# A change to a kernel

A Trainium2 kernel in raw Bass. Each change is traced through the code before it is run; then its result is given, and at the end why.

## The inputs

From the reference program:

~~~python
kernel_name = 'mk_perceiver_d1_seqx_r2_a373e8'
~~~

The reference program's inputs, by name, type and shape:

~~~text
x: float32 [8, 64, 512]
ctx_1024: float32 [8, 1601, 512]
mask_BxS2_if0: int32 [8, 1601]
L0_xattn_Wk: float32 [512, 512]
L0_xattn_bk: float32 [512]
L0_xattn_Wv: float32 [512, 512]
L0_xattn_bv: float32 [512]
L0_xattn_Wq: float32 [512, 512]
L0_xattn_bq: float32 [512]
L0_xattn_Woff: float32 [80, 512]
L0_xattn_boff: float32 [80]
L0_xattn_Wo: float32 [512, 512]
L0_xattn_bo: float32 [512]
L0_attn_log_A: float32 [512]
L0_attn_W_B: float32 [512, 512]
L0_attn_b_B: float32 [512]
L0_attn_W_C: float32 [512, 512]
L0_attn_b_C: float32 [512]
L0_attn_W_D: float32 [512, 512]
L0_attn_b_D: float32 [512]
L0_attn_log_dt: float32 [1]
L0_ffn_router_weight: float32 [16, 512]
L0_ffn_router_bias: float32 [16]
L0_ffn_w_gate: float32 [16, 256, 512]
L0_ffn_w_up: float32 [16, 256, 512]
L0_ffn_w_down: float32 [16, 512, 256]
~~~

## The kernel

This version passes the check below. Parts that the changes do not touch are left out, as marked.

~~~python
from contextlib import ExitStack
import numpy as np
import concourse.bass as bass
from concourse import mybir
P = 128
B, S, D, M = 8, 64, 512, 1601
T = B * S
NT = T // P
KC = D // P
H, NK = 16, 5
HD = D // H
NB = 13
DEAD = 32
E, I = 16, 256
# ... lines 15 to 18 left out
AX = mybir.AxisListType
F32 = mybir.dt.float32
F16 = mybir.dt.float16
I32 = mybir.dt.int32
C_BOFF, C_REF, C_BQ, C_BB, C_LOGA, C_DT, C_VLD, C_NEGP, C_N = 0, 2, 4, 8, 12, 16, 17, 18, 19
INPUTS = [
# ... lines 25 to 32 stand in the diff
    ("tokc", (P, 5), F32), ("wgu", (E, P, KC, 2 * I), F32), ("wdn", (E, P, 2, D), F32),
]
class Queue:
    def __init__(self, sem):
        self.sem, self.n, self.at, self.items, self.last = sem, 0, {}, [], None
    def do(self, fn, mark=None, wait=()):
        if mark:
            self.n += 1
            self.at[mark] = self.n
            self.last = mark
        self.items.append((fn, mark, wait))
def emit(q, eng, queues, dsem):
    seen = {}
    for fn, mark, wait in q.items:
        for w in wait:
            who, what = w.split(".", 1)
            sem, value = (dsem[what], 16) if who == "d" else (queues[who].sem, queues[who].at[what])
            if seen.get((who, what) if who == "d" else who, 0) < value:
                seen[(who, what) if who == "d" else who] = value
                eng.wait_ge(sem, value)
        ins = fn()
        if mark:
            ins.then_inc(q.sem, 1)
def program(nc, io, out):
    with ExitStack() as ctx:
        def sb(name, shape, dt=F32):
            return ctx.enter_context(nc.sbuf_tensor(name, shape, dt))
        def sem(name):
            return ctx.enter_context(nc.semaphore(name))
        acc_r = sb("acc_r", [P, 20480])
        kv_r = sb("kv_r", [P, 8192])
        wkv_r = sb("wkv_r", [P, 4096])
# ... lines 65 to 68 left out
        rp = sb("rp", [104, 2 * T], F16)
        bkv = sb("bkv", [P, 2 * D])
        sel = sb("sel", [104, 40], F16)
        cols = sb("cols", [P, C_N])
# ... lines 73 to 79 stand in the diff
        small = sb("small", [P, 64])
        flagi = sb("flagi", [1, 1], I32)
# ... lines 82 to 85 left out
        comb = sb("comb", [P, NT, E])
        tokc = sb("tokc", [P, 5])
        cnt = sb("cnt", [1, E], I32)
        rows8 = sb("rows8", [P, 8], I32)
        psum = ctx.enter_context(nc.psum_tensor("psum", [P, 8, 512], F32))
        def bank(i):
            return psum[:, i, :]
        acc = acc_r[:, :].rearrange("p (u c) -> p u c", c=320)
        kv = kv_r[:, :].rearrange("p (b e) -> p b e", b=B)
        wkv = wkv_r[:, :].rearrange("p (k e) -> p k e", k=KC)
        ctxt = ctx_r[:, :].rearrange("p (b k m) -> p b k m", b=B, k=KC)
        qm = qm_r[:, :].rearrange("p (t n) -> p t n", t=8)
        hat = w_r[:, :].rearrange("p (s r n) -> p s r n", s=2, r=10)
# ... lines 99 to 101 left out
            return part(base, off, 2048).rearrange("p (k n) -> p k n", k=4)
        xa, xna, xta, wq, qpt = (tile4(acc_r, 2048 * i) for i in range(5))
# ... lines 104 to 111 stand in the diff
        sm = w_r[:, 704:768]
# ... lines 113 to 119 stand in the diff
        wd = tile4(w_r, 2048)
        xn2, xt2, bu, coef, xs, xn3, xt3 = (tile4(acc_r, 2048 * i) for i in range(7))
        abar = small[:, 0:4]
        dtc = small[:, 4:5]
        rw = w_r[:, 0:KC * E].rearrange("p (k e) -> p k e", k=KC)
        xh = acc_r[:, 0:1024].bitcast(F16).rearrange("p (m d) -> p m d", m=NT)
# ... lines 126 to 134 stand in the diff
        hidt = w_r[:, 1024:1280]
        rh = w_r[:, 1280:1408].bitcast(F16).rearrange("p (m e c) -> p m e c", m=NT, e=E)
        posm = w_r[:, 1408:1472]
        selc = w_r[:, 1472:1552].rearrange("p (m e) -> p m e", m=5)
        lst = w_r[:, 1552:1556]
        pad = w_r[:, 1556:1557]
        wcol = w_r[:, 1557:1558]
        NW = 4
        wbufs = [kv_r[:, 0:3072], kv_r[:, 3072:6144], acc_r[:, 14336:17408], acc_r[:, 17408:20480]]
        rt = [acc_r[:, 4096 + 1024 * i:5120 + 1024 * i] for i in range(4)]
        Q = {k: Queue(sem("s_" + k)) for k in "vapsg"}
        V, A, PE, SP, GP = Q["v"], Q["a"], Q["p"], Q["s"], Q["g"]
        dsem = {}
        ve, ae, pe, sp, gp = nc.vector, nc.scalar, nc.tensor, nc.sync, nc.gpsimd
        s_out = sem("s_out")
        def load(name, dst, src, wait=()):
            dsem[name] = sem("d_" + name)
            SP.do(lambda: sp.dma_start(dst, src).then_inc(dsem[name], 16), wait=wait)
        auto = [0]
        def v(fn, mark=None, wait=()):
            if mark is None:
                auto[0] += 1
                mark = f"auto{auto[0]}"
            own = ("v." + V.last,) if V.last else ()
# ... lines 159 to 165 stand in the diff
        load("woff", woff, io["woff"])
        load("mask", mk[:, :, :], io["mask"])
        load("loc", loct, io["loc"].broadcast_to([104, T]))
        load("ctx0", ctxt, io["ctx"][0])
# ... lines 170 to 182 stand in the diff
            A.do(lambda: ae.activation(rstd[:, :], rstd[:, :], ACT.Sqrt), f"{tag}.sd", (f"v.{tag}.var",))
            v(lambda: ve.reciprocal(rstd[:, :], rstd[:, :]), f"{tag}.rs", (f"a.{tag}.sd",))
            for m in range(NT):
                vi(lambda m=m: ve.tensor_scalar(dst[:, m, :], src[:, m, :], st2[:, m, 0:1], rstd[:, m:m + 1],
                                                ALU.subtract, ALU.mult), f"{tag}.xn{m}", (f"v.{tag}.rs",))
        def transposed(tag, src, dst, base, wait):
            for k in range(KC):
                for m in range(NT):
                    PE.do(lambda k=k, m=m: pe.transpose(psum[:, base + k, m * P:(m + 1) * P],
                                                        src[:, m, k * P:(k + 1) * P], ident[:, :]),
# ... lines 193 to 216 stand in the diff
        for g in range(2):
            product(bank(g), lambda k, g=g: woff[:, k, g, :], lambda k: qpt[:, k, :], KC, f"off{g}",
# ... lines 219 to 225 stand in the diff
                    f"kv{j}", ("d.ctx0", "d.wkv", f"v.q{j}" if j < 4 else f"v.kv{j - 4}"))
        def kv_evac(j):
# ... lines 228 to 237 left out
        def pstep(fn, mark=None, wait=()):
            steps.append((fn, mark, wait))
# ... lines 240 to 273 left out
        pstep(lambda: ve.tensor_tensor(rp[64:104, :], t1[64:104, :], rp[64:104, :], ALU.subtract), "rp")
# ... lines 275 to 287 left out
        v(lambda: ve.tensor_scalar(flagi[0:1, :], small[0:1, 33:34], 63.5, None, ALU.is_gt), "flag")
# ... lines 289 to 323 left out
                                    qm[:, t, b * S:(b + 1) * S].unsqueeze(1).broadcast_to([P, NK, S]), ALU.mult)
        def pe_spread(n, c):
# ... lines 326 to 337 stand in the diff
                for i, fn in enumerate(fns):
                    PE.do(fn, f"g{y}" if i == 1 else None, w)
        NU = len(units)
# ... lines 341 to 353 stand in the diff
                    b = 4 * half + bb
                    vi(lambda t=t, b=b, y=y: weighed(acc[:, t * 8 + b, :], t, b, 4 + y % 4), f"g{y}",
                       (f"p.g{y}", "a.qm15"))
        g_d, g_kvp, g_kvv, g_rp, g_sp, g_hat, g_low, g_gp, g_gv, g_arr = (
            sem("g_" + n) for n in ("d", "kvp", "kvv", "rp", "sp", "hat", "low", "gp", "gv", "arr"))
        g_go = {e: sem("g_go" + e) for e in "vap"}
        g_all = [g_d, g_kvp, g_kvv, g_rp, g_sp, g_hat, g_low, g_gp, g_gv, g_arr]
        g_ini = sem("g_ini")
        def rest(eng, who, body, first=None, last=None):
            def run():
                val = eng.value_load(flagi[0:1, 0:1], min_val=0, max_val=1)
                with eng.If(val):
                    if first:
                        first()
                    with eng.Fori(1, NB) as j:
                        body(j)
                        if who != "s":
                            eng.sem_inc(g_arr, 1)
                            eng.wait_ge(g_go[who], 1)
                            eng.sem_clear(g_go[who])
                        else:
                            eng.wait_ge(g_arr, 3)
                            for s in g_all:
                                eng.sem_clear(s)
                            for s in g_go.values():
                                eng.sem_inc(s, 1)
            return run
        def rest_sp(j):
            sp.dma_start(ctx_r[:, :], io["ctx"].rearrange("j p b k m -> j p (b k m)")[bass.DynSlice(j, 1), :, :]
                         .rearrange("a p n -> (a p) n")).then_inc(g_d, 16)
            sp.dma_start(vcol[:, :], io["vld"][bass.DynSlice(j, 1), :, :].rearrange("a p n -> (a p) n")).then_inc(g_d, 16)
# ... lines 385 to 426 left out
        def rest_p(j):
# ... lines 428 to 438 left out
            for n in range(NU):
                t, half = units[n]
                for c in range(3):
# ... lines 442 to 446 left out
                    mm.then_inc(g_sp, 1)
                pe.wait_ge(g_low, 3 * n + 3)
                for bb in range(4):
# ... lines 450 to 454 left out
                    mm.then_inc(g_gp, 1)
        first_done = ("v.g63", "p.g63", "v.flag")
        SP.do(rest(sp, "s", rest_sp), wait=first_done)
        V.do(rest(ve, "v", rest_v, first=rest_v_first), wait=first_done)
        A.do(rest(ae, "a", rest_a), wait=first_done)
        PE.do(rest(pe, "p", rest_p), wait=first_done)
# ... lines 461 to 466 left out
        load("wb", wb, io["wb"], free)
# ... lines 468 to 483 stand in the diff
        v(lambda: ve.tensor_reduce(sm, qk(ex), AX.X, ALU.add), None, ("a.ex",))
        v(lambda: ve.reciprocal(rc, sm))
        v(lambda: ve.tensor_scalar(rc, rc, -0.5, None, ALU.mult))
# ... lines 487 to 513 stand in the diff
        v(lambda: ve.tensor_scalar(abar, abar, dtc, -1.0, ALU.mult, ALU.mult), "adt", ("a.dt", "a.ea"))
        A.do(lambda: ae.activation(abar, abar, ACT.Exp), "abar", ("v.adt",))
        for k in range(KC):
            v(lambda k=k: ve.tensor_copy(coef[:, k, :], abar[:, k:k + 1].broadcast_to([P, T])), None, ("a.abar",))
# ... lines 518 to 524 stand in the diff
              f"xs{m}")
# ... lines 526 to 528 left out
        for m in range(NT):
            for i in range(2 * KC):
                lhs, w, k = (xt2, wd, i) if i < KC else (xs, wc, i - KC)
                PE.do(lambda m=m, i=i, lhs=lhs, w=w, k=k: pe.matmul(
# ... lines 533 to 546 stand in the diff
        prs = s0[:, 128:144 + 80]
# ... lines 548 to 557 left out
        pr = s0[:, 128:224].rearrange("p (g j) -> p g j", j=6)
# ... lines 559 to 587 left out
        v(lambda: ve.memset(selc[:, 0, :], 0.0), None, ("p.y3", "p.bu3", "v.xs3"))
# ... lines 589 to 594 stand in the diff
        PE.do(lambda: pe.matmul(psum[:, 5, 0:E], ones[:, :], sel0, start=True, stop=True), "before")
# ... lines 596 to 598 left out
        v(lambda: ve.tensor_copy(cnt[0:1, :], psum[0:1, 5, 0:E]), "cnt")
# ... lines 600 to 604 left out
        v(lambda: ve.tensor_tensor(comb[:, :, :], m3e, wsum.unsqueeze(2).broadcast_to([P, NT, E]), ALU.mult), "comb")
# ... lines 606 to 782 stand in the diff
            emit(SP, eng, Q, dsem)
        @block.vector
        def _(eng):
            emit(V, eng, Q, dsem)
        @block.scalar
        def _(eng):
            emit(A, eng, Q, dsem)
        @block.tensor
        def _(eng):
            emit(PE, eng, Q, dsem)
        @block.gpsimd
        def _(eng):
            emit(GP, eng, Q, dsem)
def laid_out(a):
# ... lines 797 to 800 left out
    ring = np.zeros((B, NB * P, D), c.dtype)
    ring[:, 0:DEAD] = c[:, M - DEAD:]
    ring[:, DEAD + 1:M + 1] = c[:, :M - DEAD]
    ctx = ring.reshape(B, NB, P, KC, P).transpose(1, 4, 0, 3, 2)
# ... lines 805 to 812 stand in the diff
    for g in range(2):
# ... lines 814 to 826 left out
    vld = ((row != DEAD) & (row <= M)).astype(f)
    cols[:, C_VLD] = vld[0, :, 0]
    cols[:, C_NEGP] = 64 - p
# ... lines 830 to 846 stand in the diff
    wgu = np.concatenate([wg, wu], 1).transpose(0, 2, 1).reshape(E, KC, P, 2 * I).transpose(0, 2, 1, 3)
    wdn = a["L0_ffn_w_down"].transpose(0, 2, 1).reshape(E, 2, P, D).transpose(0, 2, 1, 3)
    return {
# ... lines 850 to 852 left out
        "loc": np.tile(np.arange(S), B).astype(f)[None], "sel": sel, "zsel": zsel, "bsel": bsel,
# ... lines 854 to 867 left out
    arrays, io = {}, {}
# ... lines 869 to 872 left out
        io[name] = nc.dram_tensor(f"in_{name}", shape, dt, kind="ExternalInput").ap()
# ... lines 874 to 877 left out
~~~

## The check

Each version is built for the chip and then run in the instruction-level simulator with its race detector on. The run must end, and the outputs must be finite and agree with the reference within bounds. A version can fail by a data race, a semaphore race, a deadlock, NaN or inf, wrong values, a read of memory that it has not written, or a refusal by the build. The simulator fills memory that was never written with NaN and refuses most reads of bytes that still belong to an earlier tile.

## Change 1, to the kernel above

~~~diff
--- before.py
+++ after.py
@@ -25,8 +25,8 @@
     ("x", (T, D), F32), ("ctx", (NB, P, B, KC, P), F32), ("mask", (P, B, 13), I32),
     ("wkv", (P, KC, 2 * D), F32), ("bkv", (1, 2 * D), F32), ("wq", (P, KC, D), F32),
     ("woff", (P, KC, 2, 104), F32), ("cols", (P, C_N), F32), ("loc", (1, T), F32),
-    ("sel", (104, 40), F16), ("zsel", (P, 254), F32), ("bsel", (P, 64, P), F16),
-    ("ident", (P, P), F32), ("vld", (NB, P, 1), F32), ("wo", (P, 8, D), F32),
+    ("sel", (104, 40), F16), ("zsel", (P, 2, 254), F32), ("bsel", (P, 32, P), F16),
+    ("ident", (P, P), F32), ("vld", (NB, P, 1), F32), ("wo", (P, 4, D), F32),
     ("rows", (3, D), F32), ("wb", (P, KC, D), F32), ("wc", (P, KC, D), F32),
     ("wd", (P, KC, D), F32), ("rw", (P, KC, E), F32), ("rb", (1, E), F32),
     ("low", (1, 16 + 256), F32), ("ltri", (P, P), F32), ("iota", (1, T), F16),
@@ -73,7 +73,7 @@
         ident = sb("ident", [P, P])
         mk = sb("mk", [P, B, 13], I32)
         ones = sb("ones", [P, P])
-        zsel = sb("zsel", [P, 254])
+        zsel = sb("zsel", [P, 2, 254])
         st6 = sb("st6", [P, NT, 6])
         st2 = sb("st2", [P, NT, 2])
         rstd = sb("rstd", [P, NT])
@@ -104,8 +104,8 @@
         woff = part(acc_r, 10240, KC * 208).rearrange("p (k g c) -> p k g c", k=KC, g=2)
         pos = [acc_r[0:104, 11264 + 1024 * i:12288 + 1024 * i] for i in range(4)]
         loct = acc_r[0:104, 15360:15872]
-        bsel = kv_r[:, 0:4096].bitcast(F16).rearrange("p (u c) -> p u c", c=P)
-        wo = kv_r[:, 4096:8192].rearrange("p (t n) -> p t n", t=8)
+        bsel = kv_r[:, 0:2048].bitcast(F16).rearrange("p (u c) -> p u c", c=P)
+        wo = kv_r[:, 2048:4096].rearrange("p (t n) -> p t n", t=4)
         sc = w_r[:, 0:320]
         ex = w_r[:, 320:640]
         mn = w_r[:, 640:704]
@@ -113,7 +113,7 @@
         rc = w_r[:, 768:832]
         at_hi = w_r[:, 1024:1184].bitcast(F16)
         at_lo = w_r[:, 1184:1344].bitcast(F16)
-        ctxp = wkv_r[:, :].rearrange("p (t n) -> p t n", t=8)
+        ctxp = wkv_r[:, 0:2048].rearrange("p (t n) -> p t n", t=4)
         xr = tile4(ctx_r, 0)
         rowt = ctx_r[:, 2048:2048 + 3 * D].rearrange("p (r n) -> p r n", r=3)
         wb, wc = tile4(qm_r, 0), tile4(qm_r, 2048)
@@ -126,9 +126,11 @@
         xl = acc_r[:, 1024:2048].bitcast(F16).rearrange("p (m d) -> p m d", m=NT)
         iota = acc_r[:, 2048:2304].bitcast(F16)
         picks = [acc_r[:, 2304 + 256 * i:2560 + 256 * i].bitcast(F16).rearrange("p (m s) -> p m s", m=NT)
-                 for i in range(2)]
-        xg = acc_r[:, 3072:3584]
-        ltri = acc_r[:, 3584:3712]
+                 for i in range(4)]
+        xg = acc_r[:, 3328:3840]
+        ltri = acc_r[:, 3840:3968]
+        silu0 = acc_r[:, 8192:9216]
+        hid0 = acc_r[:, 9216:10240].rearrange("p (i n) -> p i n", i=2)
         ys = [acc_r[:, 8192 + 512 * i:8704 + 512 * i] for i in range(4)]
         silu = w_r[:, 512:768]
         hid = w_r[:, 768:1024]
@@ -159,7 +161,8 @@
             V.do(fn, mark, own + tuple(wait))
         def vi(fn, mark, wait=()):
             V.do(fn, mark, wait)
-        load("x", xa, io["x"].rearrange("(m p) d -> p m d", p=P))
+        for m in range(NT):
+            load(f"xin{m}", xa[:, m, :], io["x"].rearrange("(m p) d -> p m d", p=P)[:, m, :])
         load("cols", cols[:, :], io["cols"])
         load("ident", ident[:, :], io["ident"])
         load("wq", wq, io["wq"])
@@ -170,13 +173,13 @@
         load("wkv", wkv, io["wkv"])
         load("bkv", bkv[:, :], io["bkv"].broadcast_to([P, 2 * D]))
         load("sel", sel[:, :], io["sel"])
-        load("zsel", zsel[:, :], io["zsel"])
+        load("zsel", zsel[:, :, :], io["zsel"])
         load("rb", rbt[:, :], io["rb"].broadcast_to([P, E]))
         load("low", lowt[:, :], io["low"].broadcast_to([P, 272]))
         load("tokc", tokc[:, :], io["tokc"])
-        def layernorm(tag, src, dst, wait):
-            for m in range(NT):
-                vi(lambda m=m: ve.bn_stats(st6[:, m, :], src[:, m, :]), f"{tag}.st{m}", wait)
+        def stats(tag, src, m, wait):
+            vi(lambda: ve.bn_stats(st6[:, m, :], src[:, m, :]), f"{tag}.st{m}", wait)
+        def layernorm(tag, src, dst):
             for m in range(NT):
                 vi(lambda m=m: ve.bn_aggr(st2[:, m, :], st6[:, m, :]), f"{tag}.ag{m}", (f"v.{tag}.st{m}",))
             v(lambda: ve.tensor_scalar(rstd[:, :], st2[:, :, 1], EPS, None, ALU.add), f"{tag}.var")
@@ -193,24 +196,29 @@
                           f"{tag}.t{k}" if m == NT - 1 else None,
                           (f"v.{tag}.xn{m}", "d.ident") + tuple(wait))
             for k in range(KC):
-                A.do(lambda k=k: ae.activation(dst[:, k, :], bank(base + k), ACT.Copy), f"{tag}.xt{k}",
-                     (f"p.{tag}.t{k}",))
+                if k % 2:
+                    A.do(lambda k=k: ae.activation(dst[:, k, :], bank(base + k), ACT.Copy), f"{tag}.xt{k}",
+                         (f"p.{tag}.t{k}",))
+                else:
+                    vi(lambda k=k: ve.tensor_copy(dst[:, k, :], bank(base + k)), f"{tag}.xt{k}", (f"p.{tag}.t{k}",))
         def product(banks, lhs, rhs, n, mark, wait=(), rows=P, cols_=D):
             for k in range(n):
                 PE.do(lambda k=k: pe.matmul(banks[0:rows, 0:cols_], lhs(k), rhs(k), start=(k == 0), stop=(k == n - 1)),
                       mark if k == n - 1 else None, wait if k == 0 else ())
         vi(lambda: ve.memset(ones[:, :], 1.0), "ones")
-        layernorm("l1", xa, xna, ("d.x",))
+        for m in range(NT):
+            stats("l1", xa, m, (f"d.xin{m}",))
+        layernorm("l1", xa, xna)
         transposed("l1", xna, xta, 0, ())
         vi(lambda: ve.memset(qm_r[:, :], 1.0), "qm1")
         for m in range(4):
             product(bank(4 + m), lambda k, m=m: wq[:, k, m * P:(m + 1) * P], lambda k: xta[:, k, :], KC, f"q{m}",
-                    ("d.wq", "a.l1.xt3"))
+                    ("d.wq", "a.l1.xt3", "v.l1.xt2"))
             vi(lambda m=m: ve.tensor_scalar(qpt[:, m, :], bank(4 + m), cols[:, C_BQ + m:C_BQ + m + 1], None, ALU.add),
                f"q{m}", (f"p.q{m}", "d.cols"))
         for h in range(H):
             m, i = h // 4, h % 4
-            lo = 64 * (h % 2)
+            lo = 64 * (h % 2) + 32 * (h // 2 % 2)
             A.do(lambda m=m, i=i, lo=lo, h=h: ae.activation(qm[lo:lo + 32, h // 2, :], qpt[32 * i:32 * i + 32, m, :],
                                                             ACT.Copy),
                  f"qm{h}", (f"v.q{m}", "v.qm1"))
@@ -219,7 +227,7 @@
                     ("d.woff", "v.q3"), rows=104)
         vi(lambda: ve.tensor_reduce(small[:, 8:16], mk[:, :, :], AX.X, ALU.add), "msum", ("d.mask",))
         PE.do(lambda: pe.matmul(psum[:, 2, 0:B], ones[:, :], small[:, 8:16], start=True, stop=True), "msum",
-              ("v.msum", "v.ones", "a.l1.xt2"))
+              ("v.msum", "v.ones", "v.l1.xt2"))
         def kv_proj(j):
             b, half = j // 2, j % 2
             product(bank(4 + j % 4), lambda k: ctxt[:, b, k, :], lambda k: wkv[:, k, half * D:(half + 1) * D], KC,
@@ -326,12 +334,12 @@
             t, half = units[n]
             x = 3 * n + c
             fns = spread(t, half, c, x % 2)
-            w = ("v.pos.rp", "d.sel", "v.flag") + ((f"a.hat{x - 2}",) if x >= 2 else ("a.l1.xt3",))
+            w = ("v.pos.rp", "d.sel", "v.flag") + ((f"a.hat{x - 2}",) if x >= 2 else ("a.l1.xt3", "v.l1.xt2"))
             for i, fn in enumerate(fns):
                 PE.do(fn, f"sp{x}" if i == len(fns) - 1 else None, w)
-        def pe_sample(n):
+        def pe_sample(n, bbs):
             t, half = units[n]
-            for bb in range(4):
+            for bb in bbs:
                 y = 4 * n + bb
                 w = (f"v.low{3 * n + 2}", "v.kv15") + ((f"v.g{y - 4}",) if y >= 4 else ())
                 fns = sampled(t, half, bb, n % 2, 4 + y % 4)
@@ -341,13 +349,15 @@
         for n in range(NU + 1):
             if n < NU:
                 for c in range(3):
+                    if c == 2 and n:
+                        pe_sample(n - 1, (0, 1))
                     pe_spread(n, c)
                     x = 3 * n + c
                     A.do(lambda n=n, c=c, x=x: hat_abs(n % 2, c, x % 2), f"hat{x}",
                          (f"p.sp{x}",) + ((f"p.g{4 * (n - 2) + 3}",) if n >= 2 else ("v.flag",)))
                     vi(lambda n=n, c=c: hat_low(n % 2, c), f"low{x}", (f"a.hat{x}",))
             if n >= 1:
-                pe_sample(n - 1)
+                pe_sample(n - 1, (2, 3) if n < NU else range(4))
                 t, half = units[n - 1]
                 for bb in range(4):
                     y = 4 * (n - 1) + bb
@@ -468,16 +478,23 @@
         load("wc", wc, io["wc"], free)
         load("wd", wd, io["wd"], free)
         for u in range(64):
-            PE.do(lambda u=u: pe.matmul(psum[:, 0, 0:320], zsel[:, 126 - 2 * u:254 - 2 * u], acc[:, u, :],
-                                        start=(u == 0), stop=(u == 63)), "score" if u == 63 else None,
+            PE.do(lambda u=u: pe.matmul(psum[:, 0, 0:320], zsel[:, u // 8 % 2, 126 - 2 * u:254 - 2 * u], acc[:, u, :],
+                                        start=(u == 0), stop=(u == 63)), f"score{u // 16}" if u % 16 == 15 else None,
                   ("v.rest", "d.zsel", "a.hat47"))
+        for j in range(4):
+            for base, q, who in ((0, A, ae), (64, V, ve)):
+                def join(j=j, base=base, who=who):
+                    dst = acc_r[base:base + 32, 5120 * j:5120 * j + 2560]
+                    src = acc_r[base:base + 32, 5120 * j + 2560:5120 * j + 5120]
+                    return who.tensor_copy(dst, src) if who is ve else who.activation(dst, src, ACT.Copy)
+                q.do(join, f"join{j}", (f"p.score{j}",))
         def kq(ap):
             return ap.rearrange("p (k q) -> p k q", k=NK)
         def qk(ap):
             return ap.rearrange("p (k q) -> p q k", k=NK)
         def over_k(ap):
             return ap.unsqueeze(1).broadcast_to([P, NK, S])
-        v(lambda: ve.tensor_copy(sc, psum[:, 0, 0:320]), None, ("p.score",))
+        v(lambda: ve.tensor_copy(sc, psum[:, 0, 0:320]), None, ("p.score3",))
         v(lambda: ve.tensor_reduce(mn, qk(sc), AX.X, ALU.min))
         v(lambda: ve.tensor_tensor(kq(sc), kq(sc), over_k(mn), ALU.subtract), "sc")
         A.do(lambda: ae.activation(ex, sc, ACT.Exp, scale=-0.5 / HD ** 0.5), "ex", ("v.sc",))
@@ -487,27 +504,29 @@
         v(lambda: ve.tensor_tensor(kq(ex), kq(ex), over_k(rc), ALU.mult))
         v(lambda: ve.tensor_copy(at_hi, ex), "ahi")
         v(lambda: ve.tensor_tensor(at_lo, ex, at_hi, ALU.subtract), "at")
-        for u in range(64):
+        for w in range(32):
+            u = 16 * (w // 8) + w % 8
             for i, a in enumerate((at_hi, at_lo)):
-                PE.do(lambda u=u, i=i, a=a: pe.matmul(psum[:, 4 + u % 4, 0:320], bsel[:, u, :], a, start=(i == 0),
-                                                      stop=(i == 1)), f"av{u}" if i else None,
-                      ("v.at", "d.bsel") + ((f"v.av{u - 4}",) if u >= 4 else ()))
-            vi(lambda u=u: ve.tensor_tensor(acc[:, u, :], acc[:, u, :], psum[:, 4 + u % 4, 0:320], ALU.mult),
-               f"av{u}", (f"p.av{u}",))
-            if u % 4 == 3:
-                v(lambda u=u: ve.tensor_reduce(
-                    wkv_r[:, (u - 3) * S:(u + 1) * S].rearrange("p (u q) -> p u q", u=4),
-                    acc[:, u - 3:u + 1, :].rearrange("p u (k q) -> p u q k", k=NK), AX.X, ALU.add), f"ctx{u}")
+                PE.do(lambda w=w, i=i, a=a: pe.matmul(psum[:, 4 + w % 4, 0:320], bsel[:, w, :], a, start=(i == 0),
+                                                      stop=(i == 1)), f"av{w}" if i else None,
+                      ("v.at", "d.bsel") + ((f"v.av{w - 4}",) if w >= 4 else ()))
+            vi(lambda w=w, u=u: ve.tensor_tensor(acc[:, u, :], acc[:, u, :], psum[:, 4 + w % 4, 0:320], ALU.mult),
+               f"av{w}", (f"p.av{w}", "a.join3", "v.join3"))
+            if w % 4 == 3:
+                v(lambda w=w, u=u: ve.tensor_reduce(
+                    wkv_r[:, (w - 3) * S:(w + 1) * S].rearrange("p (u q) -> p u q", u=4),
+                    acc[:, u - 3:u + 1, :].rearrange("p u (k q) -> p u q k", k=NK), AX.X, ALU.add), f"ctx{w}")
         def add_row(r, dst, wait):
             vi(lambda: ve.tensor_tensor(dst, dst, rowt[:, r, :].unsqueeze(1).broadcast_to([P, NT, D]), ALU.add),
                f"row{r}", wait)
         add_row(0, xr, ("d.x2", "d.rows"))
         for m in range(NT):
-            product(bank(m), lambda k, m=m: ctxp[:, k, m * P:(m + 1) * P], lambda k: wo[:, k, :], 8, f"o{m}",
-                    ("v.ctx63", "d.wo", "v.sc"))
+            product(bank(m), lambda k, m=m: ctxp[:, k, m * P:(m + 1) * P], lambda k: wo[:, k, :], 4, f"o{m}",
+                    ("v.ctx31", "d.wo", "v.sc"))
             v(lambda m=m: ve.tensor_tensor(xr[:, m, :], xr[:, m, :], bank(m), ALU.add), f"x1.{m}", (f"p.o{m}",))
-        layernorm("l2", xr, xn2, ("v.x1.3",))
-        transposed("l2", xn2, xt2, 4, ("v.av63",))
+            stats("l2", xr, m, (f"v.x1.{m}",))
+        layernorm("l2", xr, xn2)
+        transposed("l2", xn2, xt2, 4, ("v.av31",))
         v(lambda: None or ve.memset(small[:, 48:49], 0.0))
         A.do(lambda: ae.activation(dtc, cols[:, C_DT:C_DT + 1], ACT.Exp), "dt", ("d.cols",))
         A.do(lambda: ae.activation(abar, cols[:, C_LOGA:C_LOGA + 4], ACT.Exp), "ea", ("v.rest",))
@@ -518,7 +537,7 @@
         v(lambda: ve.memset(coef.rearrange("p k (b t) -> p k b t", b=B)[:, :, :, 0:1], 0.0), "coef")
         for m in range(4):
             product(bank(m), lambda k, m=m: wb[:, k, m * P:(m + 1) * P], lambda k: xt2[:, k, :], KC, f"bu{m}",
-                    ("a.l2.xt3", "d.wb", "v.x1.3"))
+                    ("a.l2.xt3", "v.l2.xt2", "d.wb", "v.x1.3"))
             v(lambda m=m: ve.tensor_scalar(bu[:, m, :], bank(m), cols[:, C_BB + m:C_BB + m + 1], dtc, ALU.add,
                                            ALU.mult), f"bu{m}", (f"p.bu{m}",))
             v(lambda m=m: ve.tensor_tensor_scan(xs[:, m, :], coef[:, m, :], bu[:, m, :], 0.0, ALU.mult, ALU.add),
@@ -533,14 +552,22 @@
                     bank(4 + m), lhs[:, k, m * P:(m + 1) * P], w[:, k, :], start=(i == 0), stop=(i == 7)),
                     f"y{m}" if i == 7 else None, ("d.wd", "d.wc") if i < KC else (f"v.xs{k}",))
             v(lambda m=m: ve.tensor_tensor(xr[:, m, :], xr[:, m, :], bank(4 + m), ALU.add), f"x2.{m}", (f"p.y{m}",))
-        load("rw", rw, io["rw"], ("v.at", "v.ctx63", "p.av63"))
-        layernorm("l3", xr, xn3, ("v.x2.3",))
+            stats("l3", xr, m, (f"v.x2.{m}",))
+        load("rw", rw, io["rw"], ("v.at", "v.ctx31", "p.av31"))
+        layernorm("l3", xr, xn3)
         transposed("l3", xn3, xt3, 0, ("v.bu3",))
+        load("ltri", ltri, io["ltri"], ("p.y3",))
+        load("iota", iota, io["iota"].broadcast_to([P, T]), ("p.y3",))
+        for e in range(NW):
+            w = wbufs[e % NW]
+            wait = ("p.o3", "p.av31") if e < 2 else ("v.ctx31",)
+            load(f"wgu{e}", w[:, 0:2048].rearrange("p (k n) -> p k n", k=KC), io["wgu"][e], wait)
+            load(f"wdn{e}", w[:, 2048:3072].rearrange("p (i n) -> p i n", i=2), io["wdn"][e], wait)
         for m in range(NT):
             for k in range(KC):
                 PE.do(lambda m=m, k=k: pe.matmul(psum[:, 4, m * E:(m + 1) * E], xt3[:, k, m * P:(m + 1) * P],
                                                  rw[:, k, :], start=(k == 0), stop=(k == 3)),
-                      "route" if m == 3 and k == 3 else None, ("a.l3.xt3", "d.rw", "v.x2.3"))
+                      "route" if m == 3 and k == 3 else None, ("a.l3.xt3", "v.l3.xt2", "d.rw", "v.x2.3"))
         s0, s1, s2, s3 = rt
         scr = s0[:, 0:64]
         cho = s0[:, 64:128]
@@ -589,6 +616,18 @@
         for m in range(NT):
             v(lambda m=m: ve.tensor_tensor(selc[:, m + 1, :], selc[:, m, :], m3e[:, m, :], ALU.add),
               "selc" if m == NT - 1 else None)
+        def weights(e):
+            w = wbufs[e % NW]
+            return w[:, 0:2048].rearrange("p (k n) -> p k n", k=KC), w[:, 2048:3072].rearrange("p (i n) -> p i n", i=2)
+        gu0, dn0 = weights(0)
+        for i in range(4):
+            product(bank(i), lambda k, i=i: gu0[:, k, i * P:(i + 1) * P], lambda k: xt3[:, k, :], KC, f"gu0.{i}",
+                    ("d.wgu0", "a.l3.xt3", "v.l3.xt2"))
+        A.do(lambda: ae.activation(silu0, psum[:, 0:2, :].rearrange("p a n -> p (a n)"), ACT.Silu), "si0",
+             ("p.gu0.1", "p.y3"))
+        v(lambda: ve.tensor_tensor(hid0.rearrange("p i n -> p (i n)"), silu0,
+                                   psum[:, 2:4, :].rearrange("p a n -> p (a n)"), ALU.mult), "h0",
+          ("a.si0", "p.gu0.3"))
         PE.do(lambda: pe.matmul(psum[:, 4, 64:128], ltri, msel, start=True, stop=False), None, ("v.selc", "d.ltri"))
         PE.do(lambda: pe.matmul(psum[:, 4, 64:128], ones[:, :], selc[:, 0:4, :].rearrange("p m e -> p (m e)"),
                                 start=False, stop=True))
@@ -606,177 +645,217 @@
         v(lambda: ve.memset(rh[:, :, :, 3:4], 0.0))
         v(lambda: ve.tensor_copy(rh[:, :, :, 0], tokc[:, 0:NT].unsqueeze(2).broadcast_to([P, NT, E])), None,
           ("d.tokc",))
+        for m in range(NT):
+            product(bank((6, 7, 4, 5)[m]), lambda k, m=m: hid0[:, k, m * P:(m + 1) * P], lambda k: dn0[:, k, :], 2,
+                    f"gd0.{m}", ("d.wdn0", "v.h0", "a.scr") + (("v.cnt",) if m >= 2 else ()))
+            vi(lambda m=m: ve.scalar_tensor_tensor(out=xr[:, m, :], in0=bank((6, 7, 4, 5)[m]),
+                                                   scalar=comb[:, m, 0:1], in1=xr[:, m, :], op0=ALU.mult,
+                                                   op1=ALU.add), f"x3.{m}", (f"p.gd0.{m}", "v.comb"))
         v(lambda: ve.tensor_copy(rh[:, :, :, 1], comb[:, :, :]))
         v(lambda: ve.tensor_tensor(rh[:, :, :, 2], comb[:, :, :], rh[:, :, :, 1], ALU.subtract), "rh")
-        pD, pR, pG, pY, vP, vW, vX, vH, aX, aS, aT, aY, gS = (
-            sem("t_" + n) for n in ("pd", "pr", "pg", "py", "vp", "vw", "vx", "vh", "ax", "as", "at", "ay", "gs"))
-        gdma = [[sem(f"t_gd{e}_{i}") for i in range(NT)] for e in range(E)]
-        def weights(e):
-            w = wbufs[e % NW]
-            return w[:, 0:2048].rearrange("p (k n) -> p k n", k=KC), w[:, 2048:3072].rearrange("p (i n) -> p i n", i=2)
-        def tiles(eng, own, per, head, tail):
+        NE = E - 1
+        p_slot, p_turn, p_gate, p_down, v_first, v_pick, v_list, v_xg, v_hid, a_xg, a_silu, a_turn, a_y, g_sum = (
+            sem("t_" + n) for n in ("ps", "pt", "pg", "pd", "vf", "vp", "vl", "vx", "vh", "ax", "as", "at", "ay", "gs"))
+        gdma = [[sem(f"t_gd{e}_{i}") for i in range(NT)] for e in range(NE)]
+        def tiles(eng, own, tile, empty, tail, end):
             def run():
-                n = [eng.value_load(cnt[0:1, e:e + 1], min_val=0, max_val=T) for e in range(E)]
-                head()
-                for e in range(E):
-                    per(e, 0)
+                cnts = [eng.value_load(cnt[0:1, n + 1:n + 2], min_val=0, max_val=T) for n in range(NE)]
+                def before(n, fn):
+                    if n:
+                        with eng.If(cnts[n - 1] > 0):
+                            fn()
+                def skip(n, i):
+                    for s, k, lag in own:
+                        if s is v_pick:
+                            eng.wait_ge(s, 3 * n + max(i - 1, 0))
+                        else:
+                            eng.wait_ge(s, k * (NT * n + i - (lag if i else 0)))
+                    for s, k, lag in own:
+                        eng.sem_inc(s, k * min(NT - i, 3 if s is v_pick else NT))
+                for n in range(NE):
                     def level(i):
                         if i == NT:
-                            tail(e, NT - 1)
+                            tail(n, NT - 1)
                             return
-                        with eng.If(n[e] > P * i):
-                            per(e, i)
+                        with eng.If(cnts[n] > P * i):
+                            tile(n, i, before)
                             level(i + 1)
                         with eng.Else():
-                            tail(e, i - 1)
-                            for s, k, lag in own:
-                                eng.wait_ge(s, k * (4 * e + i - lag))
-                            for s, k, lag in own:
-                                eng.sem_inc(s, k * (NT - i))
-                    level(1)
+                            if i:
+                                tail(n, i - 1)
+                            else:
+                                empty(n, before)
+                            skip(n, i)
+                    level(0)
+                before(NE, end)
             return run
         def none(*_):
             pass
-        def pe_rows(e, i):
-            pe.wait_ge(vH, 4 * e + i)
+        def pe_turn(t):
+            pe.wait_ge(v_hid, t)
             for c in range(2):
                 tr = pe.transpose(psum[:, 2, c * P:(c + 1) * P], hid[:, c * P:(c + 1) * P], ident[:, :])
-            tr.then_inc(pR, 1)
-        def pe_down(e, i, dn):
-            pe.wait_ge(aT, 4 * e + i)
+            tr.then_inc(p_turn, 1)
+        def pe_down(t, n):
+            dn = weights(n + 1)[1]
+            pe.wait_ge(dsem[f"wdn{n + 1}"], 16)
+            pe.wait_ge(a_turn, t)
             for c in range(2):
                 mm = pe.matmul(bank(4), hidt[:, c * P:(c + 1) * P], dn[:, c, :], start=(c == 0), stop=(c == 1))
-            mm.then_inc(pY, 1)
-        def pe_tile(e, i):
-            t = 4 * e + i
-            first = t == 0
-            pk = picks[i % 2]
-            pe.wait_ge(vP, t + 1)
-            pe.wait_ge(vX, t)
-            pe.wait_ge(aX, t)
-            pe.wait_ge(vW, 4 * t)
-            for m in range(NT):
-                pe.matmul(psum[:, 1, 0:4], pk[:, m, :], rh[:, m, e, :], start=(m == 0), stop=(m == NT - 1))
+            mm.then_inc(p_down, 1)
+        def pe_both(n):
+            pe_turn(NT * (n + 1))
+            pe_down(NT * (n + 1), n)
+        def pe_tile(n, i, before):
+            t = NT * n + i
+            if i:
+                pk = picks[i % 2]
+                pe.wait_ge(v_pick, 3 * n + i)
+            else:
+                pk = picks[2 + n % 2]
+                pe.wait_ge(v_first, n + 1)
+            pe.wait_ge(v_xg, t)
+            pe.wait_ge(a_xg, t)
+            pe.wait_ge(v_list, 4 * t)
             for k in range(KC):
                 for j, part_ in enumerate((xh, xl)):
                     for m in range(NT):
-                        mm = pe.matmul(psum[:, 5 * (k // 2), (k % 2) * P:(k % 2 + 1) * P], part_[:, m, k * P:(k + 1) * P], pk[:, m, :],
+                        mm = pe.matmul(psum[:, 5 * (k // 2), (k % 2) * P:(k % 2 + 1) * P],
+                                       part_[:, m, k * P:(k + 1) * P], pk[:, m, :],
                                        start=(j == 0 and m == 0), stop=(j == 1 and m == NT - 1))
-            mm.then_inc(pD, 1)
-            if not first:
-                pe_rows(e, i)
-            gu, _ = weights(e)
+                if k % 2:
+                    mm.then_inc(p_slot, 1)
+            for m in range(NT):
+                mm = pe.matmul(psum[:, 1, 0:4], pk[:, m, :], rh[:, m, n + 1, :], start=(m == 0), stop=(m == NT - 1))
+            mm.then_inc(p_slot, 1)
+            if i:
+                pe_turn(t)
+            else:
+                before(n, lambda: pe_turn(t))
+            gu, _ = weights(n + 1)
+            pe.wait_ge(dsem[f"wgu{n + 1}"], 16)
+            pe.wait_ge(a_xg, t + 1)
+            for k in range(KC):
+                if k == 2:
+                    pe.wait_ge(v_xg, t + 1)
+                mm = pe.matmul(bank(3), xg[:, k * P:(k + 1) * P], gu[:, k, :], start=(k == 0), stop=(k == KC - 1))
+            mm.then_inc(p_gate, 1)
+            if i:
+                pe_down(t, n)
+            else:
+                before(n, lambda: pe_down(t, n - 1))
+        def pick(dst, n, i):
+            for m in range(NT):
+                c = m * E + n + 1
+                op = ve.tensor_scalar(dst[:, m, :], iota[:, i * P:(i + 1) * P], posm[:, c:c + 1], None, ALU.is_equal)
+            return op
+        def pick_first(n):
+            if n < NE:
+                pick(picks[2 + n % 2], n, 0).then_inc(v_first, 1)
+        def v_tile(n, i, before):
+            t = NT * n + i
+            if i:
+                ve.wait_ge(p_slot, 3 * (t - 1))
+                pick(picks[i % 2], n, i).then_inc(v_pick, 1)
+            ve.wait_ge(p_slot, 3 * t + 2)
+            ve.wait_ge(p_gate, t)
+            ve.tensor_copy(xg[:, 256:512], psum[:, 5, 0:256]).then_inc(v_xg, 1)
+            ve.wait_ge(g_sum, max(NT * (n - 1), 0))
+            ve.wait_ge(p_slot, 3 * t + 3)
+            ve.tensor_copy(lst, psum[:, 1, 0:4]).then_inc(v_list, 1)
+            ve.wait_ge(v_list, 4 * t + 1)
+            ve.tensor_tensor(wcol, lst[:, 1:2], lst[:, 2:3], ALU.add).then_inc(v_list, 1)
+            ve.tensor_scalar(pad, lst[:, 0:1], 0.0, tokc[:, 4:5], ALU.is_equal, ALU.mult).then_inc(v_list, 1)
+            ve.wait_ge(v_list, 4 * t + 3)
+            j = 4 * (n % 2) + i
+            ve.scalar_tensor_tensor(out=rows8[:, j:j + 1], in0=lst[:, 0:1], scalar=-1.0, in1=pad, op0=ALU.add,
+                                    op1=ALU.add).then_inc(v_list, 1)
             if i == 0:
-                pe.wait_ge(dsem[f"wgu{e}"], 16)
-            pe.wait_ge(vX, t + 1)
-            pe.wait_ge(aX, t + 1)
-            for k in range(KC):
-                mm = pe.matmul(bank(3), xg[:, k * P:(k + 1) * P], gu[:, k, :], start=(k == 0), stop=(k == KC - 1))
-            mm.then_inc(pG, 1)
-            if not first:
-                before = e if i else e - 1
-                pe.wait_ge(dsem[f"wdn{before}"], 16)
-                pe_down(e, i, weights(before)[1])
-        def pe_end():
-            pe_rows(E, 0)
-            pe.wait_ge(dsem[f"wdn{E - 1}"], 16)
-            pe_down(E, 0, weights(E - 1)[1])
-        def v_tile(e, i):
-            t = 4 * e + i
-            pk = picks[i % 2]
-            ve.wait_ge(pD, max(t - 1, 0) if i else t)
-            for m in range(NT):
-                op = ve.tensor_scalar(pk[:, m, :], iota[:, i * P:(i + 1) * P], posm[:, m * E + e:m * E + e + 1], None,
-                                      ALU.is_equal)
-            op.then_inc(vP, 1)
-            ve.wait_ge(pD, t + 1)
-            ve.wait_ge(pG, t)
-            ve.tensor_copy(xg[:, 256:512], psum[:, 5, 0:256]).then_inc(vX, 1)
-            ve.wait_ge(gS, max(4 * (e - 1), 0))
-            ve.tensor_copy(lst, psum[:, 1, 0:4]).then_inc(vW, 1)
-            ve.wait_ge(vW, 4 * t + 1)
-            ve.tensor_scalar(pad, lst[:, 0:1], 0.0, tokc[:, 4:5], ALU.is_equal, ALU.mult).then_inc(vW, 1)
-            ve.tensor_tensor(wcol, lst[:, 1:2], lst[:, 2:3], ALU.add).then_inc(vW, 1)
-            ve.wait_ge(vW, 4 * t + 3)
-            j = 4 * (e % 2) + i
-            ve.scalar_tensor_tensor(out=rows8[:, j:j + 1], in0=lst[:, 0:1], scalar=-1.0, in1=pad, op0=ALU.add,
-                                    op1=ALU.add).then_inc(vW, 1)
-            ve.wait_ge(aS, t + 1)
-            ve.wait_ge(pR, t)
+                pick_first(n + 1)
+            ve.wait_ge(a_silu, t + 1)
+            ve.wait_ge(p_turn, t)
             ve.scalar_tensor_tensor(out=hid, in0=silu, scalar=wcol, in1=psum[:, 3, 256:512], op0=ALU.mult,
-                                    op1=ALU.mult).then_inc(vH, 1)
-        def a_rows(e, i):
-            ae.wait_ge(pR, 4 * e + i)
-            ae.activation(hidt, psum[:, 2, 0:256], ACT.Copy).then_inc(aT, 1)
-        def a_down(e, i, y, ready):
-            ae.wait_ge(pY, 4 * e + i)
-            ae.wait_ge(gS, ready)
-            ae.activation(y, bank(4), ACT.Copy).then_inc(aY, 1)
-        def a_before(e, i):
+                                    op1=ALU.mult).then_inc(v_hid, 1)
+        def v_empty(n, before):
+            ve.wait_ge(p_slot, 3 * NT * n)
+            pick_first(n + 1)
+        def a_turned(t):
+            ae.wait_ge(p_turn, t)
+            ae.activation(hidt, psum[:, 2, 0:256], ACT.Copy).then_inc(a_turn, 1)
+        def a_down(n, i):
+            ae.wait_ge(p_down, NT * n + i)
             if i == 0:
-                a_down(e, i, ys[2 + (e - 1) % 2], max(4 * (e - 2), 0))
+                y, ready = ys[2 + (n - 1) % 2], max(NT * (n - 2), 0)
             else:
-                a_down(e, i, ys[(i - 1) % 2], 4 * e if i <= 2 else 4 * e + i - 2)
-        def a_tile(e, i):
-            t = 4 * e + i
-            ae.wait_ge(pD, t + 1)
-            ae.wait_ge(pG, t)
-            ae.activation(xg[:, 0:256], psum[:, 0, 0:256], ACT.Copy).then_inc(aX, 1)
-            if t:
-                a_rows(e, i)
-            ae.wait_ge(pG, t + 1)
-            ae.wait_ge(vH, t)
-            ae.activation(silu, psum[:, 3, 0:256], ACT.Silu).then_inc(aS, 1)
-            if t:
-                a_before(e, i)
-        def a_end():
-            a_rows(E, 0)
-            a_before(E, 0)
-        def g_scatter(y, e, i):
-            j = 4 * (e % 2) + i
+                y, ready = ys[(i - 1) % 2], NT * n if i <= 2 else NT * n + i - 2
+            ae.wait_ge(g_sum, ready)
+            ae.activation(y, bank(4), ACT.Copy).then_inc(a_y, 1)
+        def a_both(n):
+            a_turned(NT * (n + 1))
+            a_down(n + 1, 0)
+        def a_tile(n, i, before):
+            t = NT * n + i
+            ae.wait_ge(p_slot, 3 * t + 1)
+            ae.wait_ge(p_gate, t)
+            ae.activation(xg[:, 0:256], psum[:, 0, 0:256], ACT.Copy).then_inc(a_xg, 1)
+            if i:
+                a_turned(t)
+            else:
+                before(n, lambda: a_turned(t))
+            ae.wait_ge(p_gate, t + 1)
+            ae.wait_ge(v_hid, t)
+            ae.activation(silu, psum[:, 3, 0:256], ACT.Silu).then_inc(a_silu, 1)
+            if i:
+                a_down(n, i)
+            else:
+                before(n, lambda: a_down(n, 0))
+        def g_scatter(y, n, i):
+            j = 4 * (n % 2) + i
             gp.indirect_dma_start(out, bass.IndirectOffsetOnAxis(rows8[:, j:j + 1].bitcast(mybir.dt.uint32), 0), y,
                                   None, bounds_check=T + P - 1, oob_is_err=True,
-                                  compute_op=ALU.add).then_inc(gdma[e][i], 16)
-            gp.wait_ge(gdma[e][i], 16)
-            gp.sem_inc(gS, 1)
-        def g_tile(e, i):
+                                  compute_op=ALU.add).then_inc(gdma[n][i], 16)
+            gp.wait_ge(gdma[n][i], 16)
+            gp.sem_inc(g_sum, 1)
+        def g_tile(n, i, before):
             if i:
-                gp.wait_ge(aY, 4 * e + i)
-                gp.wait_ge(vW, 4 * (4 * e + i))
-                g_scatter(ys[(i - 1) % 2], e, i - 1)
-        def g_tail(e, last):
-            gp.wait_ge(aY, 4 * (e + 1))
-            gp.wait_ge(vW, 4 * (4 * e + last + 1))
-            g_scatter(ys[2 + e % 2], e, last)
+                gp.wait_ge(a_y, NT * n + i)
+                gp.wait_ge(v_list, 4 * (NT * n + i))
+                g_scatter(ys[(i - 1) % 2], n, i - 1)
+        def g_tail(n, last):
+            gp.wait_ge(a_y, NT * (n + 1))
+            gp.wait_ge(v_list, 4 * (NT * n + last + 1))
+            g_scatter(ys[2 + n % 2], n, last)
         for m in range(NT):
             SP.do(lambda m=m: sp.dma_start(out.rearrange("(m p) d -> p m d", p=P)[:, m, :], xr[:, m, :])
-                  .then_inc(s_out, 16), wait=(f"v.x2.{m}",))
+                  .then_inc(s_out, 16), wait=(f"v.x3.{m}",))
         SP.do(lambda: sp.dma_start(out.rearrange("(m p) d -> p m d", p=P)[:, NT, :], xr[:, 0, :])
               .then_inc(s_out, 16))
-        load("ltri", ltri, io["ltri"], ("p.y3",))
-        load("iota", iota, io["iota"].broadcast_to([P, T]), ("p.y3",))
-        for e in range(E):
+        for e in range(NW, E):
             w = wbufs[e % NW]
-            wait = () if e >= NW else (("p.o3", "p.av63") if e < 2 else ("v.ctx63",))
-            if e >= NW:
-                SP.do(lambda e=e: sp.wait_ge(pY, 4 * (e - NW + 1)))
-            load(f"wgu{e}", w[:, 0:2048].rearrange("p (k n) -> p k n", k=KC), io["wgu"][e], wait)
-            load(f"wdn{e}", w[:, 2048:3072].rearrange("p (i n) -> p i n", i=2), io["wdn"][e], wait)
+            if e == NW:
+                ready = ("p.gd0.3",)
+            else:
+                ready = ()
+                SP.do(lambda e=e: sp.wait_ge(p_down, NT * (e - NW)))
+            load(f"wgu{e}", w[:, 0:2048].rearrange("p (k n) -> p k n", k=KC), io["wgu"][e], ready)
+            load(f"wdn{e}", w[:, 2048:3072].rearrange("p (i n) -> p i n", i=2), io["wdn"][e], ready)
         A.do(lambda: ae.activation(xh.rearrange("p m d -> p (m d)"), xn3.rearrange("p m d -> p (m d)"), ACT.Copy),
              "xh", ("v.l3.xn3", "p.y3"))
         v(lambda: ve.tensor_tensor(xl.rearrange("p m d -> p (m d)"), xn3.rearrange("p m d -> p (m d)"),
                                    xh.rearrange("p m d -> p (m d)"), ALU.subtract), "xl", ("a.xh", "p.y3"))
-        V.do(tiles(ve, [(vP, 1, 0), (vW, 4, 0), (vX, 1, 0), (vH, 1, 0)], v_tile, none, none),
-             wait=("v.xl", "d.iota"))
-        A.do(tiles(ae, [(aX, 1, 0), (aS, 1, 0), (aT, 1, 1), (aY, 1, 1)], a_tile, none, none), wait=("v.cnt", "a.xh", "v.xl"))
-        A.do(a_end)
-        PE.do(tiles(pe, [(pD, 1, 0), (pG, 1, 0), (pR, 1, 1), (pY, 1, 1)], pe_tile, none, none),
-              wait=("v.xl", "a.xh", "v.cnt"))
-        PE.do(pe_end)
+        vi(lambda: pick(picks[2], 0, 0), "pick0", ("d.iota", "v.rh"))
+        V.do(lambda: ve.sem_inc(v_first, 1), wait=("v.pick0",))
+        V.do(tiles(ve, [(v_pick, 1, 0), (v_list, 4, 0), (v_xg, 1, 0), (v_hid, 1, 0)], v_tile, v_empty, none, none))
+        A.do(tiles(ae, [(a_xg, 1, 0), (a_silu, 1, 0), (a_turn, 1, 1), (a_y, 1, 1)], a_tile,
+                   lambda n, before: before(n, lambda: a_both(n - 1)), none, lambda: a_both(NE - 1)),
+             wait=("v.pick0", "v.xl"))
+        PE.do(tiles(pe, [(p_slot, 3, 0), (p_gate, 1, 0), (p_turn, 1, 1), (p_down, 1, 1)], pe_tile,
+                    lambda n, before: before(n, lambda: pe_both(n - 1)), none, lambda: pe_both(NE - 1)),
+              wait=("v.pick0", "v.xl", "v.x3.3"))
         GP.do(lambda: gp.wait_ge(s_out, 16 * (NT + 1)))
-        GP.do(tiles(gp, [(gS, 1, 0)], g_tile, none, g_tail), wait=("v.cnt",))
+        GP.do(tiles(gp, [(g_sum, 1, 0)], g_tile, none, g_tail, none), wait=("v.cnt",))
         SP.do(lambda: sp.wait_ge(s_out, 16 * (NT + 1)))
-        SP.do(lambda: sp.wait_ge(gS, 4 * E))
+        SP.do(lambda: sp.wait_ge(g_sum, NT * NE))
         block = ctx.enter_context(nc.Block())
         @block.sync
         def _(eng):
@@ -805,8 +884,12 @@
     mask = np.zeros((B, P * 13), a["mask_BxS2_if0"].dtype)
     mask[:, :M] = a["mask_BxS2_if0"]
     wk, wv = a["L0_xattn_Wk"], a["L0_xattn_Wv"]
-    wkv = np.stack([wk.reshape(H, HD, D), wv.reshape(H, HD, D)], 1).reshape(2 * D, D)
-    bkv = np.stack([a["L0_xattn_bk"].reshape(H, HD), a["L0_xattn_bv"].reshape(H, HD)], 1).reshape(1, 2 * D)
+    order = np.stack([np.arange(D).reshape(H, HD), D + np.arange(D).reshape(H, HD)], 1)
+    odd = np.arange(H) // 2 % 2 == 1
+    order[odd] = order[odd][:, ::-1]
+    order = order.ravel()
+    wkv = np.concatenate([wk, wv])[order]
+    bkv = np.concatenate([a["L0_xattn_bk"], a["L0_xattn_bv"]])[order][None]
     woff = np.zeros((2, 104, D), f)
     boff = np.zeros((2, 104), f)
     ref = np.zeros((2, 104), f)
@@ -830,17 +913,18 @@
     sel = np.zeros((104, 40), np.float16)
     sel[np.arange(40), np.arange(40)] = 1
     sel[64 + np.arange(40), np.arange(40)] = 1
-    zsel = np.zeros((P, 254), f)
-    zsel[0:32, 126] = 1
-    zsel[64:96, 127] = 1
-    bsel = np.zeros((P, 64, P), np.float16)
-    for u in range(64):
-        bsel[2 * u, u, 32:64] = 1
-        bsel[2 * u + 1, u, 96:128] = 1
-    wo = np.zeros((P, 8, D), f)
-    wot = a["L0_xattn_Wo"].T.reshape(8, 2, HD, D)
-    wo[32:64] = wot[:, 0].transpose(1, 0, 2)
-    wo[96:128] = wot[:, 1].transpose(1, 0, 2)
+    zsel = np.zeros((P, 2, 254), f)
+    for o in range(2):
+        zsel[32 * o:32 * o + 32, o, 126] = 1
+        zsel[64 + 32 * o:96 + 32 * o, o, 127] = 1
+    bsel = np.zeros((P, 32, P), np.float16)
+    wo = np.zeros((P, 4, D), f)
+    wot = a["L0_xattn_Wo"].T.reshape(4, 4, HD, D)
+    for i, at in enumerate((32, 96, 0, 64)):
+        wo[at:at + 32] = wot[:, i].transpose(1, 0, 2)
+        for w in range(32):
+            u = 16 * (w // 8) + w % 8 + 8 * (i // 2)
+            bsel[2 * u + i % 2, w, at:at + 32] = 1
     low4 = (np.arange(4)[None, :] < np.arange(4)[:, None]).astype(f)
     low16 = (np.arange(16)[None, :] < np.arange(16)[:, None]).astype(f)
     wg, wu = a["L0_ffn_w_gate"], a["L0_ffn_w_up"]
~~~

### Trace

1. Hunks in order.
- INPUTS and `zsel` become (P,2,254); `bsel` goes from 64 to 32 maps and `wo` from 8 to 4 slabs, with smaller views in kv_r. `ctxp` becomes 4 slabs of wkv_r.
- Four `picks`; `xg` and `ltri` move; `silu0` and `hid0` are placed at acc_r 8192:10240.
- `x` becomes four loads `xin{m}`; `stats` is split from `layernorm`.
- `transposed` evacuates even k on VectorE and odd k on ScalarE.
- `qm` rows move by 32 for odd head pairs.
- `pe_sample` is split around the third spread.
- The score gains marks and `join{j}` copies; the attention product runs 32 steps.
- ltri, iota and wgu/wdn 0..3 load earlier. Expert 0 runs densely in banks 0-3, then 6, 7, 4, 5.
- The expert loop covers 15 experts, with a skip for empty ones.
- The host packing of wkv, bkv, zsel, bsel and wo changes.

2. Do `xin{m}` and the split evacuation order the readers? `stats("l1", xa, m, (f"d.xin{m}",))` waits per slice, and `bn_aggr` waits `v.l1.st{m}`. ScalarE owns xt1 and xt3, VectorE xt0 and xt2. The consumers name both: q and the first spreads wait `a.l1.xt3` and `v.l1.xt2`; msum, on bank 2, waits `v.l1.xt2`. Bank 1, rewritten by `off1`, was released by xt3, since ScalarE's queue is FIFO. The l2 product `bu` and the l3 consumers list both names too.

3. Does the K/V swap agree everywhere? Head 2 has t=1 and `lo = 0 + 32`. The host reverses `order[odd]` for h//2 odd, so K sits on 32:64 and V on 0:32. Head 3 gives lo=96. For u=8 (t=1), `u // 8 % 2` is 1, and zsel plane 1 has ones on 32:64 in column 126 and 96:128 in column 127; the slice 110:238 sends these to outputs 16 and 17. At u=63 the slice is 0:128. All agree.

4. Join: j=0 copies units 8..15 over units 0..7 on partitions 0:32 (ScalarE) and 64:96 (VectorE). Those destination rows held even-t K, whose last reader is the score, and the wait `p.score{j}` marks u=16j+15. Later score matmuls read other units. The first product waits `a.join3` and `v.join3`, which cover every earlier join on each queue. Partition starts 0 and 64 are unchanged between source and destination.

5. Attention product: w=0 gives u=0, w=9 gives u=17, w=31 gives u=55. For w=9, i=2, the host sets row 2·(17+8)=50 on outputs 0:32; unit 25 is t=3, b=1, head 6, and `wot` index 1·4+2=6 matches. Columns (w-3)*64 to (w+1)*64 end at 2048, the size of `ctxp`. Banks 4+w%4 reuse waits `v.av{w-4}`; the o product waits `v.ctx31`, l2 waits `v.av31`.

6. Does the sample split deadlock? At n=1: sp3, sp4, g0, g1, sp5, g2, g3. g0 waits `v.low2` and `v.kv15`. At n=2, g4 waits `v.g0`, which VectorE issues at the end of trip 1, before `low6`. hat8 needs sp8, behind g4 and g5, all already feasible. At n=16 `range(4)` gives 60..63, so `p.g63` exists. The spread and sample bodies are partly left out; the sample bank is 4+y%4.

7. Space reuse for the dense expert. iota 2048:2304, picks 2304:3328, xg 3328:3840 and ltri 3840:3968 lie in old xt2, last read by `p.y3`, for which both loads wait. `silu0`/`hid0` lie in old xs; `si0` waits `p.y3`. wgu0 covers bsel, wdn0 part of wo: `("p.o3", "p.av31")` closes that. wgu2 starts at 14336, above xt3, and waits `v.ctx31`, itself behind the ScalarE joins.

8. Dense banks: gu0 fills 0..3 after both xt3 and xt2. `si0` reads banks 0-1 after gu0.1 while TensorE writes 2-3, so no bank is shared. The multiply has one PSUM and one SBUF operand. gd0 uses 6 and 7 (read by x2, already waited for through route's `v.x2.3`), then 4 and 5 behind `a.scr` and `v.cnt`. Whether left-out lines after `cnt` read banks 4 or 5 cannot be seen; nothing printed does.

9. Does `ys` clobber `hid0`, since both include 9216:10240? ScalarE's first `a_down` waits `p_down`, and TensorE enters its loop after `v.x3.3`, which waits `p.gd0.3`. Ordered.

10. Loop counters, n=0 with two tiles. TensorE ends with p_slot 6, p_gate 2, p_turn 1, p_down 1. `skip(0,2)` waits exactly those, adding 6, 2, 2, 2: 12, 4, 3, 3. The next `before(1, ...)` brings turn and down to 4. With n=0 empty, skip adds 12, 4, 4, 4 and `before` does nothing. v_pick: i=0 or 1 adds 3, i=2 adds 2, i=3 adds 1; always 3 per expert. The last expert ends through `before(NE, end)`; g_sum reaches 60 = NT*NE.

11. First picks: `v_first` gets 1 from the sem_inc after pick0, then one per `pick_first`, including `v_empty`. picks[2+(n+1)%2] was read by expert n-1, finished once p_slot passes 12n. For i≥1 the wait 3(t-1) covers every tile through t-2, and with them the last one that read the same buffer.

12. Other tile hazards. Bank 0 is read at 3t+1 while TensorE fills bank 5, then bank 5 at 3t+2 while bank 1 fills. Rewrites wait `a_xg`, `v_xg`, `v_list`. Bank 3 is rewritten only after `pe_turn(t)` waits `v_hid`; VectorE reads it after `a_silu`. Bank 4 is rewritten after `a_turn >= t`, which on FIFO ScalarE follows the previous `a_down`. rows8 slots wait g_sum ≥ 4(n-1).

13. Weight reuse: wgu4 waits `p.gd0.3`; wgu5 waits p_down ≥ 4, the end of n=0; wgu15 waits 44. A question stays for an empty expert: TensorE then never waits on `wgu{n+1}`, so a load four experts later could overwrite the buffer with no completion wait between the two DMAs. The Trainium skill's DMA page says DMAs through one engine are not ordered. This needs an expert with zero of 512 tokens; the printed lines do not show the routing counts, so it remains a possibility only.

14. Value loads: VectorE reads `cnt` after its wait on pick0, later than `cnt`; ScalarE and TensorE wait pick0; GpSimd waits `v.cnt`.

15. Weighing: no certain fault appears. The riskiest new access is `ys` over `hid0`, closed by TensorE's wait on `v.x3.3`. The residual risks are an empty expert and the unseen lines after `cnt`. The forecast is a pass.

Verdict before the run: it passes the check (chance of passing: 77 in 100).

### Result

The version failed with a data race.

~~~text
RaceCondition: Single-core race (core 0)
WRITE(kv_r) without proper synchronization with prior op WRITE(kv_r) that updates d_wgu5 to 16, but this WRITE only waited on d_wgu5 >= 0. Both are SDMA packets (numbered per (queue, engine) ring, over the whole run, in the order their producers registered them): prior is packets on HWDGE queue of SP (qSPDynamicHW) engines 0,1,2,3,4,5,6,7,8,9,10,11,12,13,14,15 (#43 on engine 0); current is packets on HWDGE queue of SP (qSPDynamicHW) engines 0,1,2,3,4,5,6,7,8,9,10,11,12,13,14,15 (#51 on engine 0): same ring (engine 0), but no packet from #43 up to (not including) #51 carries DMB or WB, and a bi [cut]
Prior Instruction I-153 :  SP DMACopy wait:S[t_pd]>=4 out=[dt.float32@kv_r_set+3072:[[8192, 128], [1, 2048]]] in=[dt.float32@in_wgu_set+1310720:[[2048, 128], [1, 2048]]] queue=qSPDynamicHW mode=Copy oob_is_err=True cce_op=AluOpType.bypass single_packet=False ant_dge_precooked=True  update:S[d_wgu5]+=16
Current Instruction I-165 :  SP DMACopy wait:S[t_pd]>=20 out=[dt.float32@kv_r_set+3072:[[8192, 128], [1, 2048]]] in=[dt.float32@in_wgu_set+2359296:[[2048, 128], [1, 2048]]] queue=qSPDynamicHW mode=Copy oob_is_err=True cce_op=AluOpType.bypass single_packet=False ant_dge_precooked=True  update:S[d_wgu9]+=16
~~~

## Trying a fix

Step 13 found it: expert 5 (`n = 4`) is empty, so `t_pd` reaches 20 without a wait on `d_wgu5`, and `wgu9` overwrites its buffer. The load must wait itself; the final loads and `pick_first`, whose empty expert also awaits no `v_first`, get the same care.

~~~diff
--- before.py
+++ after.py
@@ -752,4 +752,5 @@
         def pick_first(n):
             if n < NE:
+                ve.wait_ge(v_first, n)
                 pick(picks[2 + n % 2], n, 0).then_inc(v_first, 1)
         def v_tile(n, i, before):
@@ -836,5 +837,5 @@
                 ready = ("p.gd0.3",)
             else:
-                ready = ()
+                ready = (f"d.wgu{e - NW}", f"d.wdn{e - NW}")
                 SP.do(lambda e=e: sp.wait_ge(p_down, NT * (e - NW)))
             load(f"wgu{e}", w[:, 0:2048].rearrange("p (k n) -> p k n", k=KC), io["wgu"][e], ready)
@@ -856,5 +857,6 @@
         GP.do(tiles(gp, [(g_sum, 1, 0)], g_tile, none, g_tail, none), wait=("v.cnt",))
         SP.do(lambda: sp.wait_ge(s_out, 16 * (NT + 1)))
-        SP.do(lambda: sp.wait_ge(g_sum, NT * NE))
+        SP.do(lambda: sp.wait_ge(g_sum, NT * NE),
+              wait=tuple(f"d.{w}{e}" for e in range(E - NW, E) for w in ("wgu", "wdn")))
         block = ctx.enter_context(nc.Block())
         @block.sync
~~~

Every reload from `wgu5` on now waits for both loads four experts earlier, issued before it on SP, so no cycle arises. `wgu4` stays covered by `p.gd0.3`. Before `pick_first(n)`, exactly `n` increments of `v_first` have been issued, so that wait ends too. No space or count changes. The remaining risk is a second fault on the empty-expert path or in left-out lines, hidden by the early stop; the recounted counters make a pass likely. Chance of passing: 82 in 100.

The patched version passed the check.

The run confirms that the new waits on the older pair of loads close the race; the patched version was not run on a chip. The patch cures the fault and keeps the change whole. On the reloads it gives up only an overlap: after an empty expert, a reload now holds SP until the older pair has landed. The wait in `pick_first` and the final one on experts 12 to 15 were not tested alone, so neither is proven necessary.

## Why change 1 failed

A wait on progress orders a reload after the older load if the raise that it counts comes after a wait for that load, made by the engine that raises it or by one that it is ordered behind; here, with expert 5 empty, no such wait was made. The rule is the checker's, and the Trainium skill's DMA page agrees: sharing an engine or a queue does not order two writes; a wait for the full completion semaphore does.

The kernel before change 1 called `per(e, 0)` for every expert, so TensorE always waited on `d_wgu{e}`.

Chip harm is unclear: the two packets are eight apart, and the skill saw no stale data (for read-modify-writes) from five on, as an observation, not a guarantee.

The trace in hindsight. Step 13 reached the exact fault, then set it aside: "the printed lines do not show the routing counts, so it remains a possibility only". The forecast then rested on no expert being empty. The change itself argues the other way: the `Else` of `level(0)` and `v_empty` serve a count of zero, and that branch must be sound whatever the inputs. Step 13's thresholds recount correctly (4 for `wgu5`, 44 for `wgu15`), as do the counters of step 10; but step 10 ran the empty branch for values only, not for the weight waits it drops.

Step 11 has the same gap. "was read by expert n-1" fails when that expert is empty. If experts n-2 and n are empty too (n at least 2), TensorE makes no `v_first` wait that covers the earlier pick, and `pick_first(n + 1)` rewrites the same `picks` buffer without a completion wait on VectorE's own earlier write; if expert n has tokens, TensorE's wait for `v_first` n+1 covers it, and if expert n-2 has tokens, VectorE's own later waits, such as the one on `v_hid` in `skip`, count an instruction issued after that pick. The patched version adds that wait together with the others, so no run shows whether the checker would report its absence.

Step 15 called `ys` over `hid0` the riskiest access and forecast a pass, and the verdict gave it 77 in 100, too high with an unordered path already in hand.

To carry over. When a change lets a consumer skip its work and raise the progress semaphore anyway, check that each load's completion wait is still made by someone and that the reload of its buffer is ordered behind that wait, on the skipped path as on the full one.
